# A change to a kernel

A Trainium2 kernel in Tile. Each change is traced through the code before it is run; then its result is given, and at the end why.

## The inputs

From the reference program:

~~~python
kernel_name = 'mk_adj_preln_d1_adj_768_a9e594'
def setup_inputs(seed: int = 0):
    np.random.seed(seed)
    _w = jnp.asarray
    def _rec_inputs():
        import jax
        import jax.numpy as jnp
        _gk = jax.random.key(seed)
        x = -0.0004039 + 1 * jax.random.normal(jax.random.fold_in(_gk, 1), (128, 64, 768), jnp.float32)
        _a = jax.random.bernoulli(jax.random.fold_in(_gk, 2), 0.0625, (128, 64, 64))
        _a = jnp.logical_or(_a, jnp.swapaxes(_a, -1, -2))
        _a = jnp.logical_or(_a, jnp.eye(64, dtype=bool))
        _af = _a.astype(jnp.float32)
        adj = _af
        return x, adj
    x, adj = _rec_inputs()
    def _L0_gnn_setup():
        import jax, jax.numpy as jnp
        import numpy as np
        B, S, H, L = (32, 512, 768, 2)
        def _layer_norm(z, a, b, eps=0.001):
            mu = jnp.mean(z, axis=-1, keepdims=True)
            sigma = jnp.std(z, axis=-1, keepdims=True, ddof=1)
            return (z - mu) / (sigma + eps) * a + b
        key = jax.random.key(seed)
        ks = jax.random.split(key, 6)
        hidden_state = jax.random.normal(ks[0], (B, S, H), dtype=jnp.float32)
        adjacency_matrix = (jax.random.uniform(ks[1], (B, S, S)) < 0.2).astype(jnp.float32)
        W_left = 0.05 * jax.random.normal(ks[2], (L, H, H), dtype=jnp.float32)
        W_right = 0.05 * jax.random.normal(ks[3], (L, H, H), dtype=jnp.float32)
        W_lin = 0.05 * jax.random.normal(ks[4], (L, H, H), dtype=jnp.float32)
        b_lin = jnp.zeros((L, H), dtype=jnp.float32)
        ln_a = jnp.ones((L, H), dtype=jnp.float32)
        ln_b = jnp.zeros((L, H), dtype=jnp.float32)
        return {'hidden_state': hidden_state, 'adjacency_matrix': adjacency_matrix, 'W_left': W_left, 'W_right': W_right, 'W_lin': W_lin, 'b_lin': b_lin, 'ln_a': ln_a, 'ln_b': ln_b}
    _L0_gnn_all = _L0_gnn_setup()
    _L0_gnn_in = {k: v for k, v in _L0_gnn_all.items() if k in ('W_left', 'W_right', 'W_lin', 'b_lin', 'ln_a', 'ln_b', )}
    del _L0_gnn_all
    return {
        "x": x,
        "adj": adj,
        "L0_gnn_W_left": _L0_gnn_in["W_left"],
        "L0_gnn_W_right": _L0_gnn_in["W_right"],
        "L0_gnn_W_lin": _L0_gnn_in["W_lin"],
        "L0_gnn_b_lin": _L0_gnn_in["b_lin"],
        "L0_gnn_ln_a": _L0_gnn_in["ln_a"],
        "L0_gnn_ln_b": _L0_gnn_in["ln_b"],
    }
~~~

## The kernel

This version passes the check below. Parts that the changes do not touch are left out, as marked.

~~~python
import math
from collections import deque
from contextlib import ExitStack
import concourse.bass as bass
import concourse.tile as tile
from concourse import mybir
from concourse._compat import with_exitstack
from concourse.masks import make_identity
F32 = mybir.dt.float32
I32 = mybir.dt.int32
AF = mybir.ActivationFunctionType
ALU = mybir.AluOpType
@with_exitstack
def kernel_body(
    ctx: ExitStack,
    tc: tile.TileContext,
    x: bass.AP,
    adj2: bass.AP,
    w_left: bass.AP,
    w_right: bass.AP,
    w_lin: bass.AP,
    b_lin: bass.AP,
# ... lines 23 to 25 left out
):
    nc = tc.nc
    B, S, H = x.shape
    L = w_lin.shape[0]
    P = 128
    C = H // P
    HH = H // 2
    K2 = 2
    D = K2 * P
    PAIR = P // S
    Q = 4
    T = Q * P
    TH = T // 2
    NB = B * S // T
    assert L == 2 and PAIR == 2 and C == 3 * K2 and TH == D
    EPS_IN, EPS_LN, EPS_ATT = 1e-5, 1e-3, 1e-10
    ISTEMPER = 1.0 / math.sqrt(H)
    const = ctx.enter_context(tc.tile_pool(name="const", bufs=1))
    wpool = ctx.enter_context(tc.tile_pool(name="weights", bufs=1))
    big = ctx.enter_context(tc.tile_pool(name="big", bufs=2))
    stat = ctx.enter_context(tc.tile_pool(name="stat", bufs=4))
    dram = ctx.enter_context(tc.tile_pool(name="dram", bufs=1, space=bass.MemoryType.DRAM))
    ps_st = ctx.enter_context(tc.tile_pool(name="ps_st", bufs=1, space=bass.MemoryType.PSUM))
    ps_aux = ctx.enter_context(tc.tile_pool(name="ps_aux", bufs=2, space=bass.MemoryType.PSUM))
    ctx.enter_context(tc.manual_schedule())
    NBB = T // S
# ... lines 52 to 54 left out
    none = [None]
    def put(slot, *fs):
        plan.setdefault(slot, []).extend(fs)
    def put_all(slot, fs, step=1):
        for f in fs:
            if f is not None:
                put(slot, f)
            slot += step
        return slot
    def run(slot):
        if slot in plan:
            for f in plan.pop(slot):
                f()
        elif idle:
            f = idle.popleft()
            if f is not None:
                f()
    SRC = {"l": w_left, "r": w_right, "n": w_lin}
    RAW = {8: (0, 1), 12: (1, 1), 9: (2, 1), 13: (2, 0), 3: (0, 2), 10: (1, 2), 11: (0, 0), 6: (1, 0), 14: (2, 2)}
    W_SUMS = ((5, "+", 8, 12), (9, "+", 9, 8), (8, "+", 8, 13), (0, "+", 5, 13), (4, "+", 3, 10),
# ... lines 75 to 77 left out
    T_SUMS = (("ta", "+", "B0", "B2"), ("u1", "-", "B3", "B2"), ("u2", "-", "u1", "B0"), ("u0", "-", "B5", "B4"),
              ("u3", "-", "B1", "u0"), ("td", "+", "B3", "B4"), ("tb", "-", "B5", "B1"), ("te", "-", "B0", "u3"),
              ("tc", "+", "B1", "u2"), ("tg", "+", "B2", "B4"), ("tf", "+", "B3", "B5"))
    ORDER = ((5, "X", "ta", "+2"), (8, "Z", "u1", "-0+2"), (0, "X", "u2", "+3"), (1, "Y", "u3", "-3"),
# ... lines 82 to 84 left out
    FIRST = {0: ("X", 5), 1: ("Z", 8), 3: ("Y", 1), 5: ("V", 6), 9: ("V", 7), 12: ("V", 13)}
    W = {}
    def paced(to, f):
        nc.vector.memset(to, 0.0)
        f()
    def load_w(l, kind):
        v = SRC[kind][l].rearrange("(c p) o -> p c o", p=P)
        t = W[l, kind] = [wpool.tile([P, K2, D], F32, name=f"w_{kind}_{s}") for s in range(len(ORDER))]
        def load(s, i, j):
            nc.sync.dma_start(t[s], v[:, j * K2:(j + 1) * K2, i * D:(i + 1) * D])
        if (l, kind) in ((0, "l"), (0, "r")):
            return [lambda s=s, ij=ij: load(s, *ij) for s, ij in RAW.items()]
        return [lambda s=s, ij=ij: paced(t[s][:, 0, :1], lambda: load(s, *ij)) for s, ij in RAW.items()]
    def centre(l):
        t = W[l, "n"]
        for j in range(3):
            blocks = [s for s, (_, jj) in RAW.items() if jj == j]
            m = stat.tile([P, 3, K2], F32, name="wm", bufs=2)
            mean = stat.tile([P, K2], F32, name="wmm", bufs=2)
            def mean_of(m=m, mean=mean):
                nc.vector.reduce_sum(mean, m.rearrange("p n c -> p c n"), axis=mybir.AxisListType.X)
                nc.vector.tensor_scalar_mul(mean, mean, 1.0 / H)
# ... lines 107 to 114 left out
    def added(eng, o, sign, a, b):
        (eng.tensor_add if sign == "+" else eng.tensor_sub)(o, a, b)
    def sums_w(l, kind, eng):
        t = W[l, kind]
        return [lambda o=o, s=s, a=a, b=b: added(eng, t[o], s, t[a], t[b]) for o, s, a, b in W_SUMS]
    def later(fs, apart):
        for f in fs:
            idle.extend(none * apart)
            idle.append(f)
    HT, TS = {}, {}
    cols = []
    def tokens_of(key):
        ht = HT[key]
        r = {f"B{2 * j + t}": ht[:, j * K2:(j + 1) * K2, t * TH:(t + 1) * TH] for j in range(3) for t in range(2)}
        r.update(TS.get(key, {}))
        return r
    def sums_t(key, eng=nc.gpsimd):
        ts = TS[key] = {}
        def one(o, s, m, n):
            t = big.tile([P, K2, TH], F32, name="ts", bufs=13)
            b = tokens_of(key)
            added(eng, t, s, b[m], b[n])
            ts[o] = t
        return [lambda x=x: one(*x) for x in T_SUMS]
    def put_sums_t(key, first, step, base):
        fs = sums_t(key)
        put_all(first, fs[:5], step)
        for f, s in zip(fs[5:], (21, 22, 23, 24, 25, 27)):
            put(max(base + s, first + 5 * step), f)
    def read(p, to, i, seen):
        what = ORDER[i][3]
        for n in range(0, len(what), 2):
            sign, o = what[n], int(what[n + 1])
            if o not in seen:
                seen.add(o)
                nc.scalar.activation(to(o), p, AF.Copy, scale=1.0 if sign == "+" else -1.0)
            else:
                added(nc.vector, to(o), sign, to(o), p)
    def column(name, src):
        t = const.tile([P, C], F32, name=name)
        nc.sync.dma_start(t, src.rearrange("(c p) -> p c", p=P))
        return t
    KEPT = [[dram.tile([P, C, T], F32, name=f"h{l}_{u}") for u in range(NB)] for l in range(L)]
    ROWS = [dram.tile([NBB, S, H], F32, name=f"z_{u}") for u in range(NB)]
    ATT = [[dram.tile([P, Q, S], F32, name=f"att{l}_{u}") for u in range(NB)] for l in range(L)]
    ident = const.tile([P, P], F32, name="ident")
    make_identity(nc, ident)
    eps_in = const.tile([P, 1], F32, name="eps_in")
    nc.gpsimd.memset(eps_in, EPS_IN)
    floor = const.tile([P, 1], F32, name="floor")
    nc.gpsimd.memset(floor, 1e-30)
    diff = const.tile([P, S], I32, name="diff")
    tri = const.tile([P, 2, S], F32, name="tri")
    for h in range(PAIR):
        r = slice(h * S, (h + 1) * S)
        nc.gpsimd.iota(diff[r], pattern=[[-1, S]], base=0, channel_multiplier=1)
    nc.vector.tensor_scalar(tri[:, 0, :], diff, 0.0, None, op0=ALU.is_le)
    nc.vector.tensor_scalar(tri[:, 1, :], diff, 0.0, None, op0=ALU.is_gt)
    def mean_var(mv, halves):
        st = stat.tile([P, 2, 6], F32, name="st")
        for n in range(2):
            nc.vector.bn_stats(st[:, n, :], halves[n])
        nc.vector.bn_aggr(mv, st)
    XR, KEEP = {}, {}
    START = (0, 2, 1, 3)
    def load_rows(l, u, pool):
        XR[l, u] = []
        if (l, u) == (0, 0):
            rows = x.rearrange("(n k h) s f -> n k (h s) f", k=Q, h=PAIR)
            for g in range(2):
                t = pool.tile([P, 2, H], F32, name="x", bufs=2)
                XR[l, u].extend([t[:, 0, :], t[:, 1, :]])
            for q in START:
                nc.sync.dma_start(XR[l, u][q], rows[0, q])
            return
        for g in range(2):
            t = pool.tile([P, 2, H], F32, name="x", bufs=2)
            for a in range(4):
                i = 4 * g + a
                src = x[u * NBB + i] if l == 0 else ROWS[u][i]
                nc.sync.dma_start(t[a * 32:(a + 1) * 32], src.rearrange("(k j) h -> j k h", k=2))
            XR[l, u].extend([t[:, 0, :], t[:, 1, :]])
    def load_h(which, l, u):
        ht = HT[which, l, u] = big.tile([P, C, T], F32, name="ht")
        nc.sync.dma_start(ht, KEPT[l][u])
    def affine(which, l, u, step=1):
        def part(c0):
            for c in range(c0, c0 + step):
                ht = HT[which, l, u][:, c, :]
                nc.scalar.activation(ht, ht, AF.Relu, bias=cols[1][:, c:c + 1], scale=cols[0][:, c:c + 1])
        return [lambda c=c: part(c) for c in range(0, C if l else 0, step)]
    def transpose_rows(l, u, pool):
        key, xr, todo = (1, l, u), XR[l, u], []
        if l == 0:
            mv = stat.tile([P, Q, 2], F32, name="mv0", bufs=2)
            sd = stat.tile([P, Q], F32, name="sd0", bufs=2)
            rs = stat.tile([P, Q], F32, name="rs0", bufs=2)
            nb = stat.tile([P, Q], F32, name="nb0", bufs=2)
            def scale(q0, q1):
                def deviation():
                    nc.scalar.activation(sd[:, q0:q1], mv[:, q0:q1, 1], AF.Sqrt, bias=eps_in)
                def inverse():
                    nc.vector.reciprocal(rs[:, q0:q1], sd[:, q0:q1])
                    nc.vector.scalar_tensor_tensor(nb[:, q0:q1], mv[:, q0:q1, 0], -1.0, rs[:, q0:q1],
                                                   op0=ALU.mult, op1=ALU.mult)
                return deviation, inverse
            def norm(q):
                nc.scalar.activation(xr[q], xr[q], AF.Relu, bias=nb[:, q:q + 1], scale=rs[:, q:q + 1])
            stats = [lambda q=q: mean_var(mv[:, q, :], [xr[q][:, :HH], xr[q][:, HH:]]) for q in range(Q)]
            norms = [lambda q=q: norm(q) for q in range(Q)]
            if u == 1:
                xb = pool.tile([P, H // 32, Q, 32], F32, name="xb", bufs=1)
                total, ss = (stat.tile([P, Q], F32, name=n, bufs=1) for n in ("total", "ss0"))
                def sums(q, to, **how):
                    nc.scalar.activation(xb[:, :, q, :], xr[q].rearrange("p (b j) -> p b j", j=32),
                                         accum_out=to[:, q:q + 1], **how)
                def inverse():
                    nc.scalar.activation(sd, ss, AF.Sqrt, bias=eps_in, scale=1.0 / H)
                    nc.vector.reciprocal(rs, sd)
                    nc.vector.tensor_mul(nb, total, rs)
                todo.extend([lambda q=q: sums(q, total, func=AF.Copy) for q in range(Q)])
                todo.append(lambda: nc.scalar.mul(total, total, -1.0 / H))
                todo.extend([lambda q=q: sums(q, ss, func=AF.Square, bias=total[:, q:q + 1]) for q in range(Q)])
                todo.extend([inverse, None] + norms)
            elif u:
                for f in stats + [lambda: [f() for f in scale(0, Q)]] + norms:
                    todo.extend([f, None])
            else:
                KEEP["nb"] = nb
                dev, inv = zip(*(scale(q, q + 1) for q in range(Q)))
                todo.extend([stats[START[0]], dev[START[0]]])
                for q, after in zip(START, START[1:] + (None,)):
                    if after is not None:
                        todo.append(stats[after])
                    todo.append(inv[q])
                    if after is not None:
                        todo.append(dev[after])
                    todo.append(norms[q])
        if (l, u) == (0, 0):
            ht = HT[key] = big.tile([P, C, T], F32, name="ht")
            def turn(n, q):
                if n < 2:
                    p = ps_aux.tile([P, 2, T], F32, name="aux")
                    banks = [p[:, 0], p[:, 1]]
                else:
                    banks = [ps_st.tile([P, 2 * TH], F32, name=m) for m in ("XY", "ZV")[n - 2]]
                for m, p in enumerate(banks):
                    for c in range(3):
                        nc.tensor.transpose(p[:, c * P:(c + 1) * P],
                                            xr[q][:, (3 * m + c) * P:(3 * m + c + 1) * P], ident)
                for m, p in enumerate(banks):
                    to = ht[:, 3 * m:3 * m + 3].rearrange("p c (a g s) -> p g c a s", a=4, g=2)
                    to = to[:, q // 2, :, q % 2 * 2:q % 2 * 2 + 2, :]
                    (nc.vector.tensor_copy if n < 2 else nc.scalar.copy)(
                        to, p[:, :3 * P].rearrange("p (c a s) -> p c a s", c=3, a=2))
            for n, q in enumerate(START):
                todo.append(lambda n=n, q=q: turn(n, q))
            todo.append(lambda: nc.sync.dma_start(KEPT[l][u], ht))
            return todo
        if (l, u) != (0, 1):
            xb = pool.tile([P, H // 32, Q, 32], F32, name="xb", bufs=1)
        def store():
            to = KEPT[l][u].rearrange("(b i) c t -> i c b t", b=4)
            for a in range(4):
                nc.sync.dma_start(to[:, :, :, a * P:(a + 1) * P],
                                  xb[a * 32:(a + 1) * 32].rearrange("i (c b) q j -> i c b (q j)", b=4))
        for q in range(Q):
            todo.append(lambda q=q: nc.vector.transpose(
                xb[:, :, q, :], xr[q].rearrange("p (b j) -> p b j", j=32)))
            todo.extend(none * ((l, u) != (0, 1)))
        todo.append(store)
        return todo
    def places(pool, shapes, names):
        for n in names:
            shape, bufs = shapes[n]
            pool.tile(shape, F32, name=n, bufs=bufs)
    def pass_one(l, aside):
        with tc.tile_pool(name=f"one{l}", bufs=2, reuse_waits="tile") as sp:
            ADJ, CHAIN, M = {}, {}, {}
# ... lines 294 to 296 left out
            def load_adj(u):
                ADJ[u] = sp.tile([P, Q, 2, S], F32, name="adj")
                for h in range(PAIR):
                    nc.sync.dma_start(ADJ[u][h * S:(h + 1) * S].rearrange("p s k i -> p s (k i)"), adj_t[u, h])
            def softmax(u):
                return [lambda: next(CHAIN[u], None)] * 8
            def prepare(u):
                todo = transpose_rows(l, u, sp)
                todo.append(lambda: load_h(1, l, u))
                if u + 1 < NB:
                    todo.append(lambda: load_rows(l, u + 1, sp))
                todo.extend(softmax(u - 2) if u > 1 else [])
                todo.append(lambda: load_adj(u))
                todo.extend(none * ((9 if u > 1 else 15) if l else 0))
                return todo + affine(1, l, u)
            def project(u, k, just):
# ... lines 313 to 316 left out
                for i, (at, t, _) in ((i, (o[1], o[2], o[3])) for i, o in enumerate(ORDER)):
                    new = i in FIRST
                    if new:
                        bank[at] = ps_st.tile([P, 2 * TH], F32, name=at)
# ... lines 321 to 328 left out
                    if i == 0 and k == 0:
                        if u:
                            scores(u - 1)
                        M[u] = sp.tile([P, C, NBB, 2, S], F32, name="m", bufs=1)
# ... lines 333 to 337 left out
            def scores(u):
                ht, m, adj = HT[1, l, u], M[u], ADJ[u]
                p = ps_aux.tile([P, 2, T], F32, name="aux")[:, 0].rearrange("p (q m) -> p q m", q=Q)
# ... lines 341 to 349 left out
                def chain():
                    wm = sp.tile([P, Q, 2, S], F32, name="wm", bufs=1)
                    for k in range(2):
                        nc.gpsimd.tensor_tensor(wm[:, :, k], adj[:, :, 1 - k],
                                                tri[:, k].unsqueeze(1).to_broadcast([P, Q, S]), op=ALU.mult)
                    yield
                    flat = wm.rearrange("p q k j -> p (q k j)")
                    for i in range(0, P, 32):
                        r = wm.rearrange("p q k j -> p q (k j)")[i:i + 32, :, i % S:i % S + 95]
                        nc.vector.tensor_tensor(r, p[i:i + 32, :, i % S:i % S + 95], r, op=ALU.mult)
                        if i % S:
                            yield
                    v = adj[:, :, 0, :]
                    nc.vector.tensor_add(v, wm[:, :, 0], wm[:, :, 1])
                    yield
                    nc.scalar.activation(v, v, AF.Exp, scale=ISTEMPER)
                    yield
                    nc.vector.tensor_mul(v, v, adj[:, :, 1, :])
                    s = stat.tile([P, Q], F32, name="s", bufs=2)
                    nc.vector.reduce_sum(s, v, axis=mybir.AxisListType.X)
                    yield
                    nc.vector.tensor_scalar_add(s, s, EPS_ATT)
                    nc.vector.reciprocal(s, s)
                    nc.vector.tensor_tensor(v, v, s.unsqueeze(2).to_broadcast([P, Q, S]), op=ALU.mult)
                    yield
                    at = flat[:, :Q * S].rearrange("p (g q i) -> p g q i", g=2, q=Q)
                    nc.vector.transpose(at.rearrange("p g q i -> p q g i"),
                                        v.rearrange("p q (g j) -> p q g j", g=2))
                    to = ATT[l][u].rearrange("(b g j) q (h i) -> b h g j q i", b=2, g=2, h=2)
                    for a in range(4):
                        for g in range(2):
                            nc.sync.dma_start(to[a // 2, a % 2, g], at[a * 32:(a + 1) * 32, g])
                CHAIN[u] = chain()
            just = {}
            if l == 0:
                load_rows(0, 0, sp)
                warm = stat.tile([P, 1], F32, name="warm", bufs=1)
                nc.scalar.activation(warm, eps_in, AF.Sqrt)
                nc.sync.dma_start(dram.tile([1, 8], F32, name="first"), XR[0, 0][START[0]][:1, :8])
                for f in load_w(0, "l") + load_w(0, "r"):
                    f()
                todo = transpose_rows(0, 0, sp)
                for f in todo[:-1]:
                    f()
                load_rows(0, 1, sp)
                todo[-1]()
                def hold(of):
                    t = stat.tile([P, 1], F32, name="hold", bufs=1)
                    nc.gpsimd.tensor_copy(t, of)
                ws, vs = sums_w(0, "l", nc.gpsimd), sums_w(0, "l", nc.vector)
                hold(KEEP["nb"][:, START[-1]:START[-1] + 1])
                for f in ws[:2]:
                    f()
                t, w = deque(sums_t((1, 0, 0), nc.vector)), deque(vs[2:])
                needs = ("t", "wt", "wt", "ttwww", "wwww", "w", "tw", "t", "ww", "ww", "", "t", "t", "t", "t")
                for i, what in enumerate(needs):
                    for f in [(t if c == "t" else w).popleft() for c in what]:
                        if i < 3:
                            f()
                        else:
                            just.setdefault(i - 3, []).append(f)
                assert not t and not w
            load_adj(0)
            if l == 0:
                cols.extend([column("a_col", ln_a[0]), column("b_col", ln_b[0])])
            else:
                load_rows(l, 1, sp)
                warm = stat.tile([P, 1], F32, name="warm", bufs=1)
# ... lines 418 to 451 left out
    rows = {}
    def row(name, src, n0, n1, to):
        rows[name] = to
        nc.sync.dma_start(to, bass.AP(tensor=src.tensor, offset=src.offset + n0, ap=[[0, P], [1, n1 - n0]]))
    def bias(l):
        t = big.tile([P, 4, D], F32, name="bias", bufs=1)
        later([lambda i=i, to=to: paced(t[:, to, :1], lambda: row(f"b{i}", b_lin[l], i * D, (i + 1) * D, t[:, to]))
               for i, to in enumerate((1, 2, 0))], 3)
        bm = stat.tile([P, 3], F32, name="bm", bufs=1)
        bs = stat.tile([P, 1], F32, name="bs", bufs=1)
        def mean():
            nc.vector.reduce_sum(bm, t[:, :3], axis=mybir.AxisListType.X)
            nc.vector.reduce_sum(bs, bm, axis=mybir.AxisListType.X)
        def centred():
            nc.vector.tensor_scalar_mul(bs, bs, -1.0 / H)
            nc.vector.tensor_scalar_add(t[:, :3], t[:, :3], bs)
        def combined():
            nc.vector.tensor_add(t[:, 1], t[:, 1], t[:, 0])
            nc.vector.tensor_add(t[:, 3], t[:, 1], t[:, 2])
        def negated(n):
            nc.vector.tensor_scalar_mul(t[:, n], t[:, n], -1.0)
        later([mean, centred, combined, lambda: negated(0), lambda: negated(2)], 3)
        return t
    AHEAD = []
    PRELOAD = {0: 0, 3: 1, 5: 2, 9: 3}
    def fresh(l, i, rs):
        bank = ps_st.tile([P, 2 * TH], F32, name=FIRST[i][0])
        b = bank.rearrange("p (r d) -> p r d", r=2)[:, :len(rs)]
        if i in PRELOAD:
            nc.scalar.copy(b, rows["bias", l][:, PRELOAD[i]].unsqueeze(1).to_broadcast([P, len(rs), D]))
        return b
    def pass_two(l, aside):
        last = l == L - 1
        with tc.tile_pool(name=f"two{l}", bufs=2, reuse_waits="tile") as sp:
            if last:
                for name, src in (("a", ln_a), ("b", ln_b)):
                    row(name, src[l], 0, H, sp.tile([P, H], F32, name=name, bufs=1))
            else:
                places(sp, {"hl": ([P, Q, H], 2), "at": ([P, Q, S], 3), "x": ([P, 2, H], 2),
                            "xb": ([P, H // 32, Q, 32], 1), "z": ([P, H], 3)}, ("hl", "at", "x", "xb", "z"))
            AT, HL = {}, {}
            def load(u):
                if (2, l, u) not in HT:
                    load_h(2, l, u)
                AT[u] = sp.tile([P, Q, S], F32, name="at", bufs=3)
                nc.sync.dma_start(AT[u], ATT[l][u])
            def context(u, r):
                hl, at = HL[u], AT[u]
                lo, hi = slice(0, S), slice(S, P)
                cx = [ps_aux.tile([P, 2, T], F32, name="aux") for _ in range(2)]
                for n in range(2):
                    for (j, k, i) in ((lo, 0, lo), (hi, 0, hi), (lo, 1, hi), (hi, 1, lo)):
                        q = r + 2 * k
                        m = n if j == lo else 1 - n
                        nc.tensor.matmul(cx[k][i, m, :HH], at[j, q, :], hl[j, q, m * HH:(m + 1) * HH],
                                         start=True, stop=True)
                return [c[:, :, :HH] for c in cx]
            def batch(r, k, h):
                return 4 * (h if k == 0 else 1 - h) + r + 2 * k
            XS = {}
            def last_block(u):
                rest = big.tile([P, C, T], F32, name="ht").rearrange("p c t -> p (c t)")
                rows["-b"] = sp.tile([P, H], F32, name="nb", bufs=1)
                for r in range(2):
                    XS[u, r] = [rest[:, n * H:(n + 1) * H] for n in (2 * r, 2 * r + 1)]
                def load(r):
                    for k in range(2):
                        for h in range(PAIR):
                            nc.sync.dma_start(XS[u, r][k][h * S:(h + 1) * S], x[u * NBB + batch(r, k, h)])
                put(1, lambda: load(1))
                put(6, lambda: nc.gpsimd.tensor_scalar_mul(rows["-b"], rows["b"], -1.0))
                put(20, lambda: load(0))
                for xs, slot in zip(XS[u, 1], (22, 40)):
                    put(slot, lambda xs=xs: nc.gpsimd.tensor_add(xs, xs, rows["b"]))
            def finish_last(u, r):
                cx = context(u, r)
                zs = [sp.tile([P, H], F32, name="z", bufs=4) for _ in range(2)]
                squares = sp.tile([P, Q, H], F32, name="hl", bufs=2)
                two = "p (n d) -> p n d"
                xs = XS[u, r]
                ss = [stat.tile([P, 1], F32, name="ss_e", bufs=2) for _ in range(2)]
                rs = [stat.tile([P, 1], F32, name="sd_e", bufs=2) for _ in range(2)]
                for k in (1, 0):
                    nc.scalar.activation(squares[:, k].rearrange(two, n=2), cx[k], AF.Square, accum_out=ss[k])
                    nc.vector.tensor_tensor(zs[1 - k].rearrange(two, n=2), cx[1 - k],
                                            rows["a"].rearrange(two, n=2), op=ALU.mult)
                    nc.scalar.activation(rs[k], ss[k], AF.Sqrt, bias=floor, scale=1.0 / (H - 1.0))
                for k in (1, 0):
                    nc.vector.tensor_scalar_add(rs[k], rs[k], EPS_LN)
                    nc.vector.reciprocal(rs[k], rs[k])
                    nc.vector.scalar_tensor_tensor(zs[k], zs[k], rs[k], rows["-b"], op0=ALU.mult, op1=ALU.max)
                    nc.vector.tensor_add(xs[k], xs[k], zs[k])
                    for h, queue in enumerate((nc.sync, nc.scalar)):
                        queue.dma_start(out[u * NBB + batch(r, k, h)], xs[k][h * S:(h + 1) * S])
                return []
            def residual(u, r):
                XS[u, r] = [sp.tile([P, H], F32, name="xr", bufs=4) for _ in range(2)]
                for k in range(2):
                    for h in range(PAIR):
                        nc.sync.dma_start(XS[u, r][k][h * S:(h + 1) * S], x[u * NBB + batch(r, k, h)])
            def finish(u, r):
                cx = context(u, r)
                zs = [sp.tile([P, H], F32, name="z", bufs=4 if last else 3) for _ in range(2)]
                if last and not u and not r:
                    residual(u, r)
                two = "p (n d) -> p n d"
                ss = stat.tile([P, 2], F32, name="ss")
                sd = stat.tile([P, 2], F32, name="sd1")
                rs = stat.tile([P, 2], F32, name="rs1")
                for k in range(2):
                    nc.scalar.activation(zs[k].rearrange(two, n=2), cx[k], AF.Square, accum_out=ss[:, k:k + 1])
                nc.scalar.activation(sd, ss, AF.Sqrt, bias=floor, scale=1.0 / (H - 1.0))
                def inverse():
                    nc.vector.tensor_scalar_add(rs, sd, EPS_LN)
                    nc.vector.reciprocal(rs, rs)
                def scaled(k):
                    if last:
                        nc.vector.scalar_tensor_tensor(
                            zs[k].rearrange(two, n=2), cx[k], rs[:, k:k + 1],
                            rows["a"].rearrange(two, n=2), op0=ALU.mult, op1=ALU.mult)
                        nc.gpsimd.tensor_add(zs[k], zs[k], rows["b"])
                        return
                    if (u, r, k) == (NB - 1, 1, 1):
                        nc.vector.tensor_scalar_mul(zs[k].rearrange(two, n=2), cx[k], rs[:, k:k + 1])
                    else:
                        nc.scalar.activation(zs[k].rearrange(two, n=2), cx[k], AF.Copy, scale=rs[:, k:k + 1])
                    for h in range(PAIR):
                        nc.sync.dma_start(ROWS[u][batch(r, k, h)], zs[k][h * S:(h + 1) * S])
                def done(k):
                    if last:
                        xs = XS[u, r]
                        nc.vector.scalar_tensor_tensor(xs[k], zs[k], 0.0, xs[k], op0=ALU.max, op1=ALU.add)
                        for h in range(PAIR):
                            nc.sync.dma_start(out[u * NBB + batch(r, k, h)], xs[k][h * S:(h + 1) * S])
                        if k and u + r < NB - 1:
                            residual(u + r, 1 - r)
                return [inverse] + [lambda k=k: scaled(k) for k in range(2)] + [lambda k=k: done(k) for k in range(2)]
            def linear(u, rs, base, ends, more):
                b, w = tokens_of((2, l, u)), W[l, "n"]
                if rs[0] == 0:
                    HL[u] = sp.tile([P, Q, H], F32, name="hl", bufs=2)
                hl, seen = HL[u], set()
                bank = {"X": AHEAD.pop()}
                early = {0: 3, 2: 5, 6: 9}
                for i, (s, at, t, _) in enumerate(ORDER):
                    if i in FIRST and i not in PRELOAD:
                        bank[at] = fresh(l, i, rs)
                    p = bank[at]
                    for n, r in enumerate(rs):
                        for c in range(K2):
                            nc.tensor.matmul(p[:, n], b[t][:, c, r * P:(r + 1) * P], w[s][:, c, :],
                                             start=(i in FIRST and i not in PRELOAD and n == c == 0),
                                             stop=(c == K2 - 1), skip_group_check=True)
                        if n == 0:
                            run(base + 2 * i)
                    read(p, lambda o: hl[:, o % 2 * 2 + rs[0]:o % 2 * 2 + rs[0] + len(rs), o // 2 * D:(o // 2 + 1) * D],
                         i, seen)
                    if i in early:
                        bank[FIRST[early[i]][0]] = fresh(l, early[i], rs)
                    if i == 11 and more:
                        AHEAD.append(fresh(l, 0, more))
                    if i in ends:
                        what, slots = ends[i]
                        for f, n in zip(finish(*what), slots):
                            put(n, f)
                    run(base + 2 * i + 1)
            load(0)
            for u in range(NB):
                turn = not last and u >= NB - 2
                if u + 1 < NB:
                    load(u + 1)
                    put_all(9 if u else 15, affine(2, l, u + 1))
                    put_sums_t((2, l, u + 1), 15 if u else 21, 1, 0)
                    if turn:
                        load_rows(1, 0, sp)
                        put_all(10, transpose_rows(1, 0, sp), 2)
                    if u in aside:
                        aside[u]()
                    ends = {}
                    if u:
                        ends = {0: ((u - 1, 0), (6, 7, 8, 11, 12)), 7: ((u - 1, 1), (20, 21, 22, 30, 30))}
                    linear(u, (0, 1), 0, ends, (0, 1) if u + 2 < NB else (0,))
                    for n in sorted(plan):
                        plan[n - 30] = plan.pop(n)
                else:
                    if turn:
                        load_h(1, 1, 0)
                        put_all(28, affine(1, 1, 0), 3)
                        put_sums_t((1, 1, 0), 38, 2, 30)
                        ends = ({0: ((u - 1, 0), (12, 13, 15, 19, 21)), 11: ((u - 1, 1), (34, 35, 36, 42, 44))},
                                {4: ((u, 0), (50, 51, 52, 56, 58))})
                    else:
                        last_block(u)
                        ends = ({0: ((u - 1, 0), (12, 13, 15, 19, 21)), 9: ((u - 1, 1), (28, 29, 30, 39, 41))},
                                {2: ((u, 0), (44, 48, 51, 61, 62))})
                    linear(u, (0,), 0, ends[0], (1,))
                    linear(u, (1,), 30, ends[1], ())
                    for n in sorted(plan):
                        run(n)
                    for f in (finish_last if last else finish)(u, 1):
                        f()
    def one_aside(l):
        def begin():
            later(load_w(l, "n"), 1)
            centre(l)
            later(sums_w(l, "n", nc.gpsimd), 3)
            rows["bias", l] = bias(l)
        return begin
    def two_aside(kind):
        def begin():
            later(load_w(1, kind), 1)
            later(sums_w(1, kind, nc.gpsimd), 3)
        return begin
    pass_one(0, {1: one_aside(0)})
    pass_two(0, {1: two_aside("l"), 2: two_aside("r")})
    pass_one(1, {1: one_aside(1)})
    pass_two(1, {})
def kernel(x, adj, L0_gnn_W_left, L0_gnn_W_right, L0_gnn_W_lin, L0_gnn_b_lin, L0_gnn_ln_a, L0_gnn_ln_b):
# ... lines 670 to 685 left out
    for name, a in given.items():
        arrays[f"in_{name}_dram"] = a = np.ascontiguousarray(a)
        args.append(nc.dram_tensor(f"in_{name}_dram", a.shape, mybir.dt.from_np(a.dtype), kind="ExternalInput").ap())
    args.append(nc.dram_tensor("out_0_dram", x.shape, F32, kind="ExternalOutput").ap())
# ... lines 690 to 694 left out
~~~

## The check

Each version is built for the chip and then run in the instruction-level simulator with its race detector on. The run must end, and the outputs must be finite and agree with the reference within bounds. A version can fail by a data race, a semaphore race, a deadlock, NaN or inf, wrong values, a read of memory that it has not written, or a refusal by the build. The simulator fills memory that was never written with NaN and refuses most reads of bytes that still belong to an earlier tile. Tile gives a tile its slot at its first write; tiles of one tag take their slots in the order in which the code first writes them, while other ready work may be reordered; a deadlock over slots is found when the kernel is built.

## Change 1, to the kernel above

~~~diff
--- before.py
+++ after.py
@@ -157,25 +157,27 @@
     KEPT = [[dram.tile([P, C, T], F32, name=f"h{l}_{u}") for u in range(NB)] for l in range(L)]
     ROWS = [dram.tile([NBB, S, H], F32, name=f"z_{u}") for u in range(NB)]
     ATT = [[dram.tile([P, Q, S], F32, name=f"att{l}_{u}") for u in range(NB)] for l in range(L)]
-    ident = const.tile([P, P], F32, name="ident")
-    make_identity(nc, ident)
     eps_in = const.tile([P, 1], F32, name="eps_in")
     nc.gpsimd.memset(eps_in, EPS_IN)
     floor = const.tile([P, 1], F32, name="floor")
     nc.gpsimd.memset(floor, 1e-30)
-    diff = const.tile([P, S], I32, name="diff")
     tri = const.tile([P, 2, S], F32, name="tri")
-    for h in range(PAIR):
-        r = slice(h * S, (h + 1) * S)
-        nc.gpsimd.iota(diff[r], pattern=[[-1, S]], base=0, channel_multiplier=1)
-    nc.vector.tensor_scalar(tri[:, 0, :], diff, 0.0, None, op0=ALU.is_le)
-    nc.vector.tensor_scalar(tri[:, 1, :], diff, 0.0, None, op0=ALU.is_gt)
+    KEEP = {}
+    def constants(pool):
+        KEEP["ident"] = pool.tile([P, P], F32, name="ident", bufs=1)
+        make_identity(nc, KEEP["ident"])
+        diff = pool.tile([P, S], I32, name="diff", bufs=1)
+        for h in range(PAIR):
+            r = slice(h * S, (h + 1) * S)
+            nc.gpsimd.iota(diff[r], pattern=[[-1, S]], base=0, channel_multiplier=1)
+        nc.vector.tensor_scalar(tri[:, 0, :], diff, 0.0, None, op0=ALU.is_le)
+        nc.vector.tensor_scalar(tri[:, 1, :], diff, 0.0, None, op0=ALU.is_gt)
     def mean_var(mv, halves):
-        st = stat.tile([P, 2, 6], F32, name="st")
+        st = stat.tile([P, 2, 6], F32, name="st", bufs=2)
         for n in range(2):
             nc.vector.bn_stats(st[:, n, :], halves[n])
         nc.vector.bn_aggr(mv, st)
-    XR, KEEP = {}, {}
+    XR = {}
     START = (0, 2, 1, 3)
     def load_rows(l, u, pool):
         XR[l, u] = []
@@ -261,7 +263,7 @@
                 for m, p in enumerate(banks):
                     for c in range(3):
                         nc.tensor.transpose(p[:, c * P:(c + 1) * P],
-                                            xr[q][:, (3 * m + c) * P:(3 * m + c + 1) * P], ident)
+                                            xr[q][:, (3 * m + c) * P:(3 * m + c + 1) * P], KEEP["ident"])
                 for m, p in enumerate(banks):
                     to = ht[:, 3 * m:3 * m + 3].rearrange("p c (a g s) -> p g c a s", a=4, g=2)
                     to = to[:, q // 2, :, q % 2 * 2:q % 2 * 2 + 2, :]
@@ -382,6 +384,7 @@
                 CHAIN[u] = chain()
             just = {}
             if l == 0:
+                constants(sp)
                 load_rows(0, 0, sp)
                 warm = stat.tile([P, 1], F32, name="warm", bufs=1)
                 nc.scalar.activation(warm, eps_in, AF.Sqrt)
@@ -487,13 +490,11 @@
                 for name, src in (("a", ln_a), ("b", ln_b)):
                     row(name, src[l], 0, H, sp.tile([P, H], F32, name=name, bufs=1))
             else:
-                places(sp, {"hl": ([P, Q, H], 2), "at": ([P, Q, S], 3), "x": ([P, 2, H], 2),
-                            "xb": ([P, H // 32, Q, 32], 1), "z": ([P, H], 3)}, ("hl", "at", "x", "xb", "z"))
+                places(sp, {"hl": ([P, Q, H], 2), "at": ([P, Q, S], 2), "x": ([P, 2, H], 2),
+                            "xb": ([P, H // 32, Q, 32], 1), "z": ([P, H], 4)}, ("hl", "at", "x", "xb", "z"))
             AT, HL = {}, {}
-            def load(u):
-                if (2, l, u) not in HT:
-                    load_h(2, l, u)
-                AT[u] = sp.tile([P, Q, S], F32, name="at", bufs=3)
+            def load_at(u):
+                AT[u] = sp.tile([P, Q, S], F32, name="at", bufs=2)
                 nc.sync.dma_start(AT[u], ATT[l][u])
             def context(u, r):
                 hl, at = HL[u], AT[u]
@@ -506,6 +507,24 @@
                         nc.tensor.matmul(cx[k][i, m, :HH], at[j, q, :], hl[j, q, m * HH:(m + 1) * HH],
                                          start=True, stop=True)
                 return [c[:, :, :HH] for c in cx]
+            def context_block(u):
+                hl, at = HL[u], AT[u]
+                lo, hi = slice(0, S), slice(S, P)
+                aux = [ps_aux.tile([P, 2, T], F32, name="aux") for _ in range(2)]
+                x, y = (ps_st.tile([P, 2 * TH], F32, name=n) for n in "XY")
+                wide = {(1, 0): y, (1, 1): x, (0, 0): aux[0][:, 0], (0, 1): aux[0][:, 1]}
+                parts = {}
+                for r in (1, 0):
+                    for k in range(2):
+                        parts[r, k] = [wide[r, k], aux[1][:, k, r * D:(r + 1) * D]]
+                    rows_at = ((lo, 0, lo), (hi, 0, hi), (lo, 1, hi), (hi, 1, lo))
+                    first = [(j, k, i, int(j == hi)) for j, k, i in rows_at]
+                    then = [(j, k, i, int(j == lo)) for j, k, i in rows_at[1::2] + rows_at[::2]]
+                    for j, k, i, n in first + then:
+                        q = r + 2 * k
+                        nc.tensor.matmul(parts[r, k][n][i], at[j, q, :], hl[j, q, n * T:T + n * D],
+                                         start=True, stop=True)
+                return parts
             def batch(r, k, h):
                 return 4 * (h if k == 0 else 1 - h) + r + 2 * k
             XS = {}
@@ -529,8 +548,8 @@
                 squares = sp.tile([P, Q, H], F32, name="hl", bufs=2)
                 two = "p (n d) -> p n d"
                 xs = XS[u, r]
-                ss = [stat.tile([P, 1], F32, name="ss_e", bufs=2) for _ in range(2)]
-                rs = [stat.tile([P, 1], F32, name="sd_e", bufs=2) for _ in range(2)]
+                of = stat.tile([P, 2, 2], F32, name="of", bufs=1)
+                ss, rs = ([of[:, n, k:k + 1] for k in range(2)] for n in range(2))
                 for k in (1, 0):
                     nc.scalar.activation(squares[:, k].rearrange(two, n=2), cx[k], AF.Square, accum_out=ss[k])
                     nc.vector.tensor_tensor(zs[1 - k].rearrange(two, n=2), cx[1 - k],
@@ -549,15 +568,66 @@
                 for k in range(2):
                     for h in range(PAIR):
                         nc.sync.dma_start(XS[u, r][k][h * S:(h + 1) * S], x[u * NBB + batch(r, k, h)])
+            def finish_block(u, more):
+                parts = context_block(u)
+                tiles = ((0, 0), (0, 1), (1, 0), (1, 1))
+                zs = {t: sp.tile([P, H], F32, name="z", bufs=4) for t in tiles}
+                cut = (slice(0, T), slice(T, H))
+                for t in ((1, 1), (1, 0)):
+                    nc.vector.tensor_copy(zs[t][:, cut[0]], parts[t][0])
+                    parts[t][0] = zs[t][:, cut[0]]
+                    if t == (1, 1):
+                        AHEAD.append(fresh(l, 0, more))
+                ss = stat.tile([P, Q, 2], F32, name="ssb", bufs=2)
+                sd = stat.tile([P, Q], F32, name="sdb", bufs=2)
+                rs = stat.tile([P, Q], F32, name="rsb", bufs=2)
+                def squares(t):
+                    junk = zs[0, t[1]]
+                    for n in range(2):
+                        nc.scalar.activation(junk[:, cut[n]], parts[t][n], AF.Square,
+                                             accum_out=ss[:, 2 * t[0] + t[1], n:n + 1])
+                def deviation():
+                    nc.vector.reduce_sum(sd, ss, axis=mybir.AxisListType.X)
+                    nc.scalar.activation(sd, sd, AF.Sqrt, bias=floor, scale=1.0 / (H - 1.0))
+                def inverse():
+                    nc.vector.tensor_scalar_add(rs, sd, EPS_LN)
+                    nc.vector.reciprocal(rs, rs)
+                def scaled(t):
+                    by = rs[:, 2 * t[0] + t[1]:2 * t[0] + t[1] + 1]
+                    for n in range(2):
+                        to = zs[t][:, cut[n]]
+                        if last:
+                            nc.vector.scalar_tensor_tensor(to, parts[t][n], by, rows["a"][:, cut[n]],
+                                                           op0=ALU.mult, op1=ALU.mult)
+                        else:
+                            nc.scalar.activation(to, parts[t][n], AF.Copy, scale=by)
+                    if last:
+                        nc.gpsimd.tensor_add(zs[t], zs[t], rows["b"])
+                    else:
+                        kept(u, *t, zs[t])
+                order = ((1, 1), (1, 0), (0, 0), (0, 1))
+                put_each = lambda slots, f: [put(n, lambda t=t: f(t)) for n, t in zip(slots, order)]
+                put_each((25, 26, 28, 29), squares)
+                put(30, deviation)
+                put(32, inverse)
+                put_each((33, 34, 35, 36), scaled)
+                if last:
+                    put_each((37, 39, 41, 43), lambda t: added_to(u, *t, zs[t]))
+            def kept(u, r, k, z):
+                for h in range(PAIR):
+                    nc.sync.dma_start(ROWS[u][batch(r, k, h)], z[h * S:(h + 1) * S])
+            def added_to(u, r, k, z):
+                xs = XS[u, r][k]
+                nc.vector.scalar_tensor_tensor(xs, z, 0.0, xs, op0=ALU.max, op1=ALU.add)
+                for h in range(PAIR):
+                    nc.sync.dma_start(out[u * NBB + batch(r, k, h)], xs[h * S:(h + 1) * S])
             def finish(u, r):
                 cx = context(u, r)
-                zs = [sp.tile([P, H], F32, name="z", bufs=4 if last else 3) for _ in range(2)]
-                if last and not u and not r:
-                    residual(u, r)
+                zs = [sp.tile([P, H], F32, name="z", bufs=4) for _ in range(2)]
                 two = "p (n d) -> p n d"
-                ss = stat.tile([P, 2], F32, name="ss")
-                sd = stat.tile([P, 2], F32, name="sd1")
-                rs = stat.tile([P, 2], F32, name="rs1")
+                ss = stat.tile([P, 2], F32, name="ss", bufs=2)
+                sd = stat.tile([P, 2], F32, name="sd1", bufs=2)
+                rs = stat.tile([P, 2], F32, name="rs1", bufs=2)
                 for k in range(2):
                     nc.scalar.activation(zs[k].rearrange(two, n=2), cx[k], AF.Square, accum_out=ss[:, k:k + 1])
                 nc.scalar.activation(sd, ss, AF.Sqrt, bias=floor, scale=1.0 / (H - 1.0))
@@ -575,16 +645,10 @@
                         nc.vector.tensor_scalar_mul(zs[k].rearrange(two, n=2), cx[k], rs[:, k:k + 1])
                     else:
                         nc.scalar.activation(zs[k].rearrange(two, n=2), cx[k], AF.Copy, scale=rs[:, k:k + 1])
-                    for h in range(PAIR):
-                        nc.sync.dma_start(ROWS[u][batch(r, k, h)], zs[k][h * S:(h + 1) * S])
+                    kept(u, r, k, zs[k])
                 def done(k):
                     if last:
-                        xs = XS[u, r]
-                        nc.vector.scalar_tensor_tensor(xs[k], zs[k], 0.0, xs[k], op0=ALU.max, op1=ALU.add)
-                        for h in range(PAIR):
-                            nc.sync.dma_start(out[u * NBB + batch(r, k, h)], xs[k][h * S:(h + 1) * S])
-                        if k and u + r < NB - 1:
-                            residual(u + r, 1 - r)
+                        added_to(u, r, k, zs[k])
                 return [inverse] + [lambda k=k: scaled(k) for k in range(2)] + [lambda k=k: done(k) for k in range(2)]
             def linear(u, rs, base, ends, more):
                 b, w = tokens_of((2, l, u)), W[l, "n"]
@@ -608,18 +672,23 @@
                          i, seen)
                     if i in early:
                         bank[FIRST[early[i]][0]] = fresh(l, early[i], rs)
-                    if i == 11 and more:
+                    if i == 11 and more and 12 not in ends:
                         AHEAD.append(fresh(l, 0, more))
                     if i in ends:
                         what, slots = ends[i]
-                        for f, n in zip(finish(*what), slots):
-                            put(n, f)
+                        if slots:
+                            for f, n in zip(finish(*what), slots):
+                                put(n, f)
+                        else:
+                            finish_block(what, more)
                     run(base + 2 * i + 1)
-            load(0)
+            if (2, l, 0) not in HT:
+                load_h(2, l, 0)
             for u in range(NB):
                 turn = not last and u >= NB - 2
+                put(4, lambda u=u: load_at(u))
                 if u + 1 < NB:
-                    load(u + 1)
+                    load_h(2, l, u + 1)
                     put_all(9 if u else 15, affine(2, l, u + 1))
                     put_sums_t((2, l, u + 1), 15 if u else 21, 1, 0)
                     if turn:
@@ -628,8 +697,13 @@
                     if u in aside:
                         aside[u]()
                     ends = {}
-                    if u:
-                        ends = {0: ((u - 1, 0), (6, 7, 8, 11, 12)), 7: ((u - 1, 1), (20, 21, 22, 30, 30))}
+                    if 0 < u < NB - 2:
+                        ends = {12: (u - 1, None)}
+                    elif u:
+                        ends = {5: ((u - 1, 0), (16, 17, 18, 24, 26)), 11: ((u - 1, 1), (28, 29, 30, 37, 39))}
+                    if last and u:
+                        for r, slot in enumerate((14, 18)):
+                            put(slot, lambda u=u, r=r: residual(u - 1, r))
                     linear(u, (0, 1), 0, ends, (0, 1) if u + 2 < NB else (0,))
                     for n in sorted(plan):
                         plan[n - 30] = plan.pop(n)
@@ -638,11 +712,13 @@
                         load_h(1, 1, 0)
                         put_all(28, affine(1, 1, 0), 3)
                         put_sums_t((1, 1, 0), 38, 2, 30)
-                        ends = ({0: ((u - 1, 0), (12, 13, 15, 19, 21)), 11: ((u - 1, 1), (34, 35, 36, 42, 44))},
+                        ends = ({1: ((u - 1, 0), (13, 14, 16, 20, 22)), 11: ((u - 1, 1), (34, 35, 36, 42, 44))},
                                 {4: ((u, 0), (50, 51, 52, 56, 58))})
                     else:
                         last_block(u)
-                        ends = ({0: ((u - 1, 0), (12, 13, 15, 19, 21)), 9: ((u - 1, 1), (28, 29, 30, 39, 41))},
+                        for r, slot in enumerate((2, 14)):
+                            put(slot, lambda r=r: residual(u - 1, r))
+                        ends = ({1: ((u - 1, 0), (13, 14, 16, 20, 22)), 9: ((u - 1, 1), (28, 29, 30, 39, 41))},
                                 {2: ((u, 0), (44, 48, 51, 61, 62))})
                     linear(u, (0,), 0, ends[0], (1,))
                     linear(u, (1,), 30, ends[1], ())
~~~

### Trace

1. The hunks in order:
   - `ident` and `diff` leave `const` for `constants(pool)`, filled in pool `one0`. `KEEP` is defined earlier and `st` goes to 2 buffers.
   - The transposes read `KEEP["ident"]`, and `constants(sp)` runs at the start of `pass_one(0)`.
   - `places` has `at` 3 to 2 and `z` 3 to 4. `load` becomes `load_at`.
   - `context_block` is new: two `aux` tiles plus `X` and `Y` of `ps_st`.
   - `finish_last` packs `ss` and `rs` into `of`.
   - `finish_block`, `kept` and `added_to` are new. `finish` loses its `residual` calls.
   - `linear` dispatches key 12 to `finish_block`. `pass_two` gets `put(4, load_at)`, new `ends` and slots for `residual`.

2. Constants. `make_identity`, both `iota` calls and the two `tensor_scalar` writes of `tri` are issued before `load_rows(0, 0, sp)`. The printed readers of `KEEP["ident"]` (the `turn` calls) and of `tri` (`chain`) come later, within `one0`'s life or from `const`. Every byte has its writer first.

3. Does SBUF still fit in `two0`, where `z` grows? In bytes per partition: weights 45×2048 = 92160; `ht` 24576; `ts` 26624; `bias` 4096; sum 147456. `two0`: `hl` 24576, `at` 2048, `x` 12288, `xb` 12288, `z` 12288 = 63488. `const`: `tri` 512 and four 32-byte tiles = 640. `stat`, small tiles rounded to 32 bytes: 13 two-buffer tags at 64 = 832, `st` 128, seven single ones 224, giving 1184. The total is 212768 against about 208 KiB = 212992, the usable size in the Trainium skill's SBUF page. It fits on the visible tiles with little left; `two1` is 60416, smaller. A hidden tile could alter this, but no printed line exceeds it.

4. Slots in time. NB = 16, and `linear` runs slots 0 to 29, after which the remainder shifts by 30. For u = 1 to 13, `finish_block(u-1)` is issued at i = 12, after `run(24)`. Its `squares` run at 25, 26, 28, 29; `deviation`, `inverse` and `scaled` land at 0, 2 and 3 to 6 of the next trip; the last layer's `added_to` lands at 7, 9, 11, 13. All slots are still ahead when they are put.

5. Can `z` deadlock with 4 buffers? First-write order is (1,1), (1,0), (0,1), (0,0), because `squares` uses `zs[0, t[1]]` as junk. In a middle trip all four are finished by slot 13 and the next block writes after slot 24. At u = 14, `finish(13, 0)` comes at i = 5, after `run(10)`; it needs the first two slots, whose last uses are at 7 and 9. `finish(13, 1)` at i = 11 needs the other two, finished by 13. At u = 15, `finish(14, 0)` takes tiles finished by 26 of the trip before, and `finish(14, 1)` takes those finished by 9, at i = 9 or 11. The uses precede in every case.

6. `at` and `hl` with two buffers. `AT[u]` at slot 4 takes the place of `AT[u-2]`, last read by `context_block(u-2)` at i = 12 of trip u-1. At u = 15 it replaces `AT[13]`, last read at i = 11 of u = 14. `HL[u]` follows the same distance, and `squares` of `finish_last` takes `HL[14]`'s slot after `finish(14, 1)`.

7. `aux`. `finish_block` holds both until slot 6 of the next trip; the next user is i = 12, or i = 5 at u = 14. `finish(13, 1)` is scaled at 29 and 0; `finish(14, 0)` asks at i = 1. Scaling at 14 and 16 precedes i = 9. The reads are issued first.

8. Are `X` and `Y` free at i = 12? `X` is, since the old code already took a fresh `X` at i = 11. For `Y` the `ORDER` rows are left out, so nothing printed says whether items 13 and 14 use it. After the block, `zs[1,1]` copies `x` out before `AHEAD.append(fresh(l, 0, more))`, and `zs[1,0]` copies `y` out before the next trip's i = 0 takes `Y`. Then `more` is (0, 1), as u ≤ 13. At u = 14, key 12 is absent and i = 11 appends as before, so `AHEAD.pop()` always finds one.

9. Does `context_block` compute the right sums? `n * T:T + n * D` gives 0:512 and 512:768; the outputs are one full bank and 256 columns of `aux[1][:, k]`. Each destination gets one matmul with K = 64 and `start=True`. A `start` clears flag bits over the bank, not data, as the Trainium skill's PSUM page states, so the r = 1 columns beside r = 0 keep their values and nothing accumulates.

10. Row tiles in one bank. The r = 1 order writes y-lo (row lo), aux1.0-hi (row hi), x-hi (lo), aux1.1-lo (hi), y-hi (hi), x-lo (hi), aux1.0-lo (lo), aux1.1-hi (lo). The row tiles meeting in one bank write different partition halves, hence different quadrants; the skill's measured collision is per bank × quadrant. The same bytes are never written twice.

11. Operands. PSUM is read by VectorE and ScalarE only, with one PSUM input each; GpSimd adds `zs` and `rows["b"]`, both SBUF. `reduce_sum(sd, ss)` folds [P,4,2] to [P,4] after eight accumulations fill `ss`. In `of`, each inner list yields [P,1] slices written before use.

12. Residual rows. `residual(u-1, r)` at 14 and 18 precedes its `added_to` at 7 to 13 of the next trip, which precedes the next 14. At u = 14 the `done` calls are at 24, 26, 7, 9; at u = 15 `residual(14, r)` is at 2 and 14, with `done` at 20, 22, 39, 41. `XS` of block 15 comes from `last_block`. Four `xr` buffers suffice.

13. Do busier slots starve `idle` in `pass_two(0)`? Two kinds need 2×(9×2 + 17×4) = 172 pops. Free slots: 15 at u = 1, 10 each for u = 2 to 13, 8 at u = 14, 30 at u = 15, so 173. The queue empties by one slot, leaving aside any hidden leftover.

14. Forecast: no fault is established. The riskiest access is `y` in `context_block` at i = 12; its visible successor is closed by `nc.vector.tensor_copy(zs[t][:, cut[0]], parts[t][0])`, while its predecessor rests on hidden `ORDER` rows. The thin SBUF margin comes next. A pass is the likelier outcome.

Verdict before the run: it passes the check (chance of passing: 70 in 100).

### Result

The version passed the check. It also gave the right result on a Trainium2 chip.

## Why change 1 passed

A near version failed with a data race:

~~~text
PsumBankConflict: PSUM bank conflict (core 0): PE WRITE(aux_6487) and the earlier PE WRITE(aux_6487) both use PSUM bank 5, partitions 0-31, and nothing orders them: the earlier instruction is PE instruction #3596 and engine PE is only synchronized with PE instructions through #3588. PSUM collision: two Tensor Engine matmuls from different row tiles (stationary operands at SBUF partitions 64 and 0, tiling mode 64x64) write the same PSUM bank quadrant (partitions 0-63 and 0-63) without ordering. The PE array runs different row tiles of one tiling mode concurrently; on trn2 this is NRT error 1004 (PSUM_COLLISION) at 4 or more fp32 columns per matmul and silently wrong sums at 1-2 columns.
[cut]
~~~

From that version to this one:

~~~diff
--- before.py
+++ after.py
@@ -517,5 +517,5 @@
                 for r in (1, 0):
                     for k in range(2):
-                        parts[r, k] = [wide[r, k], aux[1][:, r, k * D:(k + 1) * D]]
+                        parts[r, k] = [wide[r, k], aux[1][:, k, r * D:(r + 1) * D]]
                     rows_at = ((lo, 0, lo), (hi, 0, hi), (lo, 1, hi), (hi, 1, lo))
                     first = [(j, k, i, int(j == hi)) for j, k, i in rows_at]
~~~

The riskiest place is the narrow part of `context_block`. Matmuls with stationary rows `lo` (partition 0) and `hi` (partition 64) share a PSUM bank there.

In the passing version `aux[1][:, k, r * D:(r + 1) * D]` picks the bank by `k`. For k = 0, `hi` rows write the upper partition half and `lo` rows the lower. For k = 1 it is the reverse. The loop over `r` repeats the same pairing in other columns, so each bank quadrant meets only one row tile. `wide` gives each (r, k) its own bank, with the same split.

The near version used `aux[1][:, r, k * D:(k + 1) * D]`, which put both `k` in one bank. There (hi, 1, lo) and then (lo, 0, lo) both write partitions 0-63. This is the pair that the message describes: row tiles at 64 and 0, partitions 0-63, unordered. Disjoint columns do not help.

The deciding rule is in the message and in the Trainium skill's PSUM page: TensorE writes from different row tiles of one tiling mode into one bank × quadrant collide unless ordered. AWS's sentence on that page forbids the whole bank. The measured rule and the message are per quadrant, and the chip run gave the right result.

The trace in hindsight. The forecast was right. Step 10 decided it: its eight-matmul order recounts correctly, and its "different partition halves, hence different quadrants" is what the near version breaks.

Step 3 recounts to 212768 bytes of about 208 KiB, and step 13 to 172 pops against 173 free slots. The 17 sums in step 13 follow from `needs` and its assert.

Steps 3, 8 and 13 kept doubts over left-out lines: a hidden tile, `Y` use by later items, and leftover idle work. The pass settles that none of these breaks this version. The chip run gave the right result as well.

To carry over. When matmuls of different row tiles are packed into shared PSUM banks, list for each bank and partition quadrant which stationary start partitions write it.
